# A change to a kernel

A Trainium2 kernel in raw Bass. Each change is traced through the code before it is run; then its result is given, and at the end why.

## The inputs

From the reference program:

~~~python
kernel_name = 'mk_seq_postln_d2_jaxref_r4_633cd6'
~~~

The reference program's inputs, by name, type and shape:

~~~text
L0_attn_x: float32 [4, 1024, 256]
L0_attn_A: float32 [16]
L0_attn_W_b: float32 [16, 256]
L0_attn_b_b: float32 [16]
L0_attn_W_c: float32 [256, 16]
L0_attn_b_c: float32 [256]
L0_attn_D: float32 [256]
L0_attn_W_t: float32 [1, 256]
L0_attn_b_t: float32 [1]
L0_attn_W_o: float32 [256, 256]
L0_attn_b_o: float32 [256]
L0_ffn_Wg: float32 [256, 8]
L0_ffn_W1: float32 [8, 256, 512]
L0_ffn_b1: float32 [8, 512]
L0_ffn_W2: float32 [8, 512, 256]
L0_ffn_b2: float32 [8, 256]
L1_attn_ln_w: float32 [256]
L1_attn_ln_b: float32 [256]
L1_attn_W_qkv: float32 [256, 768]
L1_attn_b_qkv: float32 [768]
L1_attn_W_proj: float32 [256, 256]
L1_attn_b_proj: float32 [256]
L1_ffn_w_gate: float32 [704, 256]
L1_ffn_w_up: float32 [704, 256]
L1_ffn_w_down: float32 [256, 704]
~~~

## The kernel

This version passes the check below. Parts that the changes do not touch are left out, as marked.

~~~python
from contextlib import ExitStack
import numpy as np
import concourse.bass as bass
from concourse import mybir
F32 = mybir.dt.float32
F32R = mybir.dt.float32r
U32 = mybir.dt.uint32
ALU = mybir.AluOpType
ACT = mybir.ActivationFunctionType
AX = mybir.AxisListType
P = 128
B, S, D = 4, 1024, 256
N = 16
TT = S // P
DC = D // P
HALF = 512
NH = S // HALF
E, HID = 8, 512
# ... lines 19 to 23 left out
KT = S // P
STACK = 3 * DH
MROWS = STACK + 2
ROW = 64
LEAD = 12
I = 704
# ... lines 30 to 34 left out
LN_EPS = 1e-5
STEP = float(2 ** 22 + 16)
BIG = 3.0e38
ST = 256
SA = ST // P
TILES = 2 * B * S // ST + E - 1
# ... lines 41 to 44 left out
I32 = mybir.dt.int32
class Flow:
    def __init__(self, sem, per):
        self.sem, self.per, self.seen = sem, per, 0
# ... lines 49 to 56 stand in the diff
    def inc(self, ins, by=1):
        ins.then_inc(self.sem, by)
        self.seen += by
    def wait(self, eng, n):
        eng.wait_ge(self.sem, n)
def transformer(nc, xT, state_cols, WtT, WbT, Wc4, WoT, Dv, bo, sel, Wg, W1, b1, W2, b2, rev,
                lnw_d, lnb_d, Wqkv, bqkv_d, Wproj, bproj, w_gate, w_up, w_down, ident_d, out):
    ctx = ExitStack()
    with ctx:
        def sb(name, shape, dt=F32):
            return ctx.enter_context(nc.sbuf_tensor(name, shape, dt))
        def sem(name):
# ... lines 69 to 85 left out
        X = sb("X", [P, TT, D])
        XT = sb("XT", [P, DC, S])
        st = sb("st", [P, TT, 6])
        mv = sb("mv", [P, TT, 2])
        ve = sb("ve", [P, 2, TT])
        lnv = sb("lnv", [P, 2, TT])
        y0 = sb("y0", [P, 2, TT])
        yt = sb("yt", [P, 2, TT])
        rstd = sb("rstd", [P, 2, TT])
        rt = sb("rt", [P, 6, T2, E])
        r1 = sb("r1", [P, 8, T2])
        rsA = sb("rsA", [P, T2])
# ... lines 98 to 103 stand in the diff
        keep = sb("keep", [P, E * T2])
        count = sb("count", [P, E])
        M2 = sb("M2", [P, E, T2])
        run = sb("run", [P, E * T2])
        rank = sb("rank", [P, E * T2])
        pick = sb("pick", [P, 2, T2, E])
        sv = sb("sv", [P, B, 2, TT])
        svb = sb("svb", [P, 2, TT])
        full = sb("full", [P, E, S * B // ST])
# ... lines 113 to 117 left out
        posb = sb("posb", [P, 2, TT], U32)
# ... lines 119 to 131 left out
        Qs = sb("Qs", [P, NB, S], F32R)
        Ks = sb("Ks", [P, NB, S], F32R)
        Qh = sb("Qh", [P, DC, S], F32R)
        Kh = sb("Kh", [P, DC, S], F32R)
        Ql1 = sb("Ql1", [P, S], F32R)
        Kl1 = sb("Kl1", [P, S], F32R)
        V = sb("V", [P, KT, HEADS, 32])
        Pb = sb("Pb", [P, 2, 4, HALF])
        OT = sb("OT", [P, 4, S])
        MX = sb("MX", [P, 2, 2, TT, 2])
        NM = sb("NM", [P, 2, TT])
        NMs = sb("NMs", [P, 2, 2, TT], F32R)
# ... lines 144 to 150 stand in the diff
        R2 = Vf[:, 0:TT * D].rearrange("p (t d) -> p t d", t=TT)
        Pbf = Pb[:, :, :, :].rearrange("p k g n -> p (k g n)")
        Qhf = Qh[:, :, :].rearrange("p c s -> p (c s)").bitcast(F32)
        Khf = Kh[:, :, :].rearrange("p c s -> p (c s)").bitcast(F32)
        xTb = [v[:, 2 * S * k:2 * S * (k + 1)].rearrange("p (c s) -> p c s", c=DC) for v in (OTf, Pbf) for k in range(2)]
        hh_sb = Kl1[:, :].bitcast(F32)
        aa = Vf[:, 3 * S:4 * S]
        bu = Vf[:, S:2 * S]
        Xa = [X[:, :, :], Qhf.rearrange("p (t d) -> p t d", t=TT)]
        W1t = [Pf[k][:, 0:2 * HID].rearrange("p (c n) -> p c n", c=DC) for k in range(2)]
        W2t = [Pf[k][:, 2 * HID:].rearrange("p (c d) -> p c d", d=D) for k in range(2)]
        Xm = [OTf[:, k * SA * D:(k + 1) * SA * D].rearrange("p (a d) -> p a d", a=SA) for k in range(3)]
        XTm = [OTf[:, (3 + k) * DC * ST:(4 + k) * DC * ST].rearrange("p (c n) -> p c n", c=DC) for k in range(1)]
        HTm = [OTf[:, (2 + k) * HC * ST:(3 + k) * HC * ST].rearrange("p (c n) -> p c n", c=HC) for k in range(2)]
        Ym = [Vf[:, S + k * SA * D:S + (k + 1) * SA * D].rearrange("p (a d) -> p a d", a=SA) for k in range(2)]
        b2t = [Vf[:, 2 * S + k * D:2 * S + (k + 1) * D] for k in range(2)]
        XTm.append(Vf[:, 3 * S:3 * S + DC * ST].rearrange("p (c n) -> p c n", c=DC))
        entry = lambda v, n: v.rearrange("p (n w) -> p n w", n=2 * TT)
        lowhot = [entry(v, P) for v in (OTf[:, 0:2 * S], OTf[:, 2 * S:], Vf[:, 0:2 * S], Vf[:, 2 * S:])]
        highhot = [entry(v[:, 0:2 * TT * COLS], COLS) for v in (
            Khf, XT[:, :, :].rearrange("p c s -> p (c s)"), X[:, :, :].rearrange("p t d -> p (t d)"), Qhf)]
        GT = XT[:, 0, 0:HALF].rearrange("p (c o n) -> p c o n", c=DC, o=DC)
        HmT = XT[:, 1, 0:D].rearrange("p (o n) -> p o n", o=DC)
# ... lines 174 to 183 stand in the diff
        XW = Pf[1][:, TT * D // 2:]
        SGb, Hb, qn_h, qm_h, HQ = (OTf[:, k * I:(k + 1) * I] for k in range(5))
        HT = Pf[1][:, 0:IC * P].rearrange("p (c n) -> p c n", c=IC)
# ... lines 187 to 189 left out
        PS = ctx.enter_context(nc.psum_tensor("PS", [P, 8, HALF], F32))
        def h_dram(name, shape):
            return nc.dram_tensor(name, shape, F32, kind="Internal").ap()
        x_mid = h_dram("x_mid", [B * S, D])
        y_slot = h_dram("y_slot", [TILES * ST, D])
        s_const = sem("s_const")
        s_pro = sem("s_pro")
        s_proA = sem("s_proA")
        s_scan = sem("s_scan")
        s_proT = sem("s_proT")
        s_wq = sem("s_wq")
        s_wld = [sem(f"s_wld{w}") for w in range(3)]
        s_late = sem("s_late")
        s_wqn = sem("s_wqn")
        s_wtr = sem("s_wtr")
        s_wev = sem("s_wev")
        s_one = sem("s_one")
        UN = 2 * TT * 2
# ... lines 208 to 224 stand in the diff
            "tab", "b1", "w1a", "w1b", "w2a", "w2b", "xa", "xb", "xc", "b2a", "b2b", "wgs", "wgc", "gt", "gte", "gw", "hm", "ht", "hte", "hw",
            "tp", "te", "hp", "hr", "yp", "ye", "sta", "stb")}
        spare = {k: sem("s_held_" + k) for k in ("sp", "pool", "act", "dve", "pe")}
        def hold(eng, name):
            eng.sem_inc(spare[name], 1)
# ... lines 230 to 248 left out
        WN = [Khf[0:WP, :].rearrange("p (t k) -> p t k", t=WT),
              XT[:, :, :].rearrange("p c s -> p (c s)")[0:WP, :].rearrange("p (t k) -> p t k", t=WT),
              X[:, :, :].rearrange("p t d -> p (t d)")[:, 0:DC * I].rearrange("p (t k) -> p t k", t=DC)]
        WQ1, WQ2 = Ql1[:, :].bitcast(F32), Kl1[:, :].bitcast(F32)
        turns = []
        for w, wT in enumerate((wgT, wuT)):
# ... lines 255 to 265 left out
        def _(sp):
            def load(dst, src, done=s_const):
                sp.dma_start(dst, src).then_inc(done, 16)
# ... lines 269 to 278 left out
            for b in range(B):
                sp.dma_start(xTb[b], xT.rearrange("(c p) s -> p c s", p=P)[:, :, b * S:(b + 1) * S]).then_inc(s_wq, 16)
# ... lines 281 to 288 left out
            def load_ffn(w, src):
                sp.dma_start(WN[w], src.rearrange("(t p) k -> p t k", p=WP if w < 2 else P)).then_inc(s_wld[w], 16)
            for b in range(B):
                C["xn"].wait(sp, TT * (b + 1))
                C[f"mid{b % 2}"].inc(sp.dma_start(x_mid[b * S:(b + 1) * S, :].rearrange("(t p) d -> p t d", p=P), Xa[b % 2]), by=16)
            C["tab"].wait(sp, 1)
            def load_w1(k):
                e = sp.value_load(tab[0:1, k:k + 1], min_val=0, max_val=E - 1)
                if k >= 2:
                    C["hp"].wait(sp, HC * (k - 1))
                C["w1a" if k % 2 == 0 else "w1b"].inc(sp.dma_start(
                    W1t[k % 2], W1[bass.ds(e, 1), :, :].rearrange("o (c p) n -> p (o c) n", p=P)), by=16)
                return e
            def load_w2(k, e):
                if k >= 2:
                    C["yp"].wait(sp, SA * (k - 1))
                if k == 0:
                    C["ix"].wait(sp, 2)
                C["w2a" if k % 2 == 0 else "w2b"].inc(sp.dma_start(
                    W2t[k % 2], W2[bass.ds(e, 1), :, :].rearrange("o (c p) n -> p (o c) n", p=P)), by=16)
                if k >= 2:
                    C["ye"].wait(sp, k - 1)
                C["b2a" if k % 2 == 0 else "b2b"].inc(sp.dma_start(
                    b2t[k % 2], b2[bass.ds(e, 1), :].to_broadcast([P, D])), by=16)
            def store_y(k):
                C["ye"].wait(sp, k + 1)
                C["sta" if k % 2 == 0 else "stb"].inc(sp.dma_start(
                    y_slot[k * ST:(k + 1) * ST, :].rearrange("(a p) d -> p a d", p=P), Ym[k % 2]), by=16)
            e_now = load_w1(0)
            for k in range(TILES):
# ... lines 319 to 324 left out
                if k in (1, 4, 7):
                    for q in range(2):
                        C[f"mid{q}"].wait(sp, 16 * B // 2)
# ... lines 328 to 330 left out
            sp.wait_ge(s_wev, len(turns))
            sp.wait_ge(s_one, 1)
            for k in range(NB):
                for a in range(2):
                    sp.dma_start(Ks[ROW * a + STACK:ROW * a + MROWS, k, :].bitcast(F32), ones[:, :]).then_inc(s_one, 16)
            with sp.Fori(0, B) as b:
                for p in range(NP):
                    k = p % NB
                    if p == NB:
                        F["qkv"].wait(sp, b, 8)
                    if p >= NB:
                        F["bp"].wait(sp, b, 2 * KT * (p - NB + 1))
                    for dst, high, parts in ((Qs, Qh, (0, 1, 0)), (Ks, Kh, (0, 0, 1))):
                        low = Ql if dst is Qs else Kl
                        if p == 0:
                            F["qkv"].wait(sp, b, 2 if dst is Qs else 4)
                        for a in range(2):
                            h = 2 * p + a
                            c, r = h // CH, (h % CH) * DH
                            hi, lo = high[r:r + DH, c, :].bitcast(F32), low[c][r:r + DH, :].bitcast(F32)
# ... lines 351 to 357 stand in the diff
                                           X[:, :, :]), by=16)
                F["outd"].wait(sp, b, 16)
                sp.sem_inc(F["xfree"].sem, 1)
                F["xfree"].seen += 1
            sp.wait_ge(F["outd"].sem, 16 * B)
        @block.gpsimd
        def _(pool):
# ... lines 365 to 375 left out
            for k in range(TILES):
                if k >= 3:
                    C["tp"].wait(pool, k - 2)
                for a in range(SA):
                    C[("xa", "xb", "xc")[k % 3]].inc(pool.indirect_dma_start(
                        Xm[k % 3][:, a, :], None, x_mid[:, :], bass.IndirectOffsetOnAxis(idx[:, SA * k + a:SA * k + a + 1], 0)), by=16)
# ... lines 382 to 384 left out
            with pool.Fori(0, B) as b:
                F["qsf"].wait(pool, b, 1)
                hold(pool, "pool")
                F["xin"].inc(pool.dma_start(
                    Xin, x_mid.rearrange("(n p) d -> p n d", p=P)[:, bass.ds(b * TT, TT), :]), by=16)
# ... lines 390 to 401 stand in the diff
                    F["sld"].wait(pool, b, turn_slot(p) + 1)
                    if p >= NB:
                        F["bp"].wait(pool, b, 2 * KT * (p - NB + 1))
                    hold(pool, "pool")
                    for a in range(2):
                        for hl in range(2):
                            r, at = ROW * a + STACK + hl, (2 * a + hl) * TT
                            F["mrow"].inc(pool.dma_start(
                                Qs[r:r + 1, p % NB, :].rearrange("o (t q) -> o t q", t=TT).bitcast(F32),
                                MR[at:at + TT, p % 2, :].bitcast(F32)), by=16)
            pool.wait_ge(s_one, 1 + 16 * 2 * NB)
        @block.scalar
        def _(act):
            act.preload_act_table_set("natural_log_exp_and_others")
            act.wait_ge(s_const, N_CONST)
            C["gt"].wait(act, 1)
            C["gte"].inc(act.activation(XT[:, 0, 0:HALF], PS[:, 4, :], ACT.Copy))
            act.wait_ge(s_proT, 1)
            C["hm"].inc(act.activation(Hm, PS[:, 7, 0:D], ACT.Copy))
            act.wait_ge(s_proT, 2)
            act.wait_ge(s_pro, 3)
            act.activation(aa.rearrange('p (h n) -> p h n', h=NH), PS[:, 0:2, :], ACT.Exp, scale=-1.0, bias=cols[:, 6:7]).then_inc(s_proA, 1)
            act.activation(bu.rearrange('p (h n) -> p h n', h=NH), PS[:, 2:4, :], ACT.Identity, bias=cols[:, 2:3]).then_inc(s_proA, 1)
            C["ht"].wait(act, 1)
            C["hte"].inc(act.activation(XT[:, 1, 0:D], PS[:, 6, 0:D], ACT.Copy))
            C["gw"].wait(act, 1)
            C["gw"].inc(act.activation(Gm[:, :, D:DW], PS[:, 5, E:E + DC * E].rearrange("p (c e) -> p c e", c=DC), ACT.Copy))
            C["hw"].wait(act, 1)
            for b in range(B):
                ins = act.activation(Hz[32 * b:32 * b + 32, b, D:DW], PS[32 * b:32 * b + 32, 5, 4 * E:5 * E], ACT.Copy)
            C["hw"].inc(ins)
            act.wait_ge(s_scan, 1)
            act.activation(aa[:, :], aa[:, :], ACT.Exp, scale=cols[:, 0:1]).then_inc(s_proA, 1)
            def normalise(h):
                b, q = h // 2, h // 2 % 2
                C["ve"].wait(act, h + 1)
                C["rs"].inc(act.activation(lnv[:, 0, 0:4], ve[:, 0, 0:4], ACT.Ln))
                C["rs"].wait(act, 2 * h + 1)
                C["rs"].inc(act.activation(y0[:, 0, 0:4], lnv[:, 0, 0:4], ACT.Exp, scale=-0.5))
                C["nm"].wait(act, h + 1)
                if b >= 2 and h % 2 == 0:
                    C[f"mid{q}"].wait(act, 16 * (b // 2))
                for t in range(4):
                    C["xn"].inc(act.activation(Xa[q][:, 4 * (h % 2) + t, :], PS[:, 4 * (h % 2) + t, 0:D], ACT.Identity,
                                               scale=rsA[:, 4 * (h % 4) + t:4 * (h % 4) + t + 1],
                                               bias=nmA[:, 4 * (h % 4) + t:4 * (h % 4) + t + 1]))
            for h in range(2 * B):
                normalise(h)
                if h in (4, 7):
                    C["df"].wait(act, 1 + h // 7)
                    C["ee"].inc(act.activation(r1[:, 5, :], r1[:, 4, :], ACT.Exp))
            act.wait_ge(s_late, N_LATE)
            def x_turned(k):
# ... lines 455 to 457 left out
                C["te"].inc(act.activation(XTm[k % 2], PS[:, 0, :].rearrange("p (c n) -> p c n", c=DC), ACT.Copy))
            x_turned(0)
            C["b1"].wait(act, 1)
            for k in range(TILES):
                if k >= 2:
                    C["yp"].wait(act, SA * (k - 1))
                for hc in range(HC):
                    C["hp"].wait(act, HC * k + hc // 2 * 2 + 2)
                    C["hr"].inc(act.activation(HTm[k % 2][:, hc, :], PS[:, 2 + 2 * (k % 2) + hc // 2, hc % 2 * ST:(hc % 2 + 1) * ST],
                                               ACT.Relu, bias=b1t[:, k, hc:hc + 1]))
                if k + 1 < TILES:
                    x_turned(k + 1)
                if k in w_tile:
                    n = w_tile.index(k)
                    _, dst, rows, width = turns[n]
                    act.wait_ge(s_wtr, n + 1)
                    act.activation(dst, PS[0:rows, 1, 0:width], ACT.Copy).then_inc(s_wev, 1)
# ... lines 475 to 490 stand in the diff
                        F["trp"].wait(act, b, base + u + 1)
                        dst = XT[:, c, th * HALF:(th + 1) * HALF]
                        if scale is None:
                            ins = act.activation(dst, PS[:, u, :], ACT.Copy)
                        else:
# ... lines 496 to 504 stand in the diff
                    c, w, th = u // 4, (u % 4) // 2, u % 2
# ... lines 506 to 519 stand in the diff
                            n = 2 * (KT * p + kt) + qh
                            F["bp"].wait(act, b, n + 1)
                            if n >= 4:
                                F["pv"].wait(act, b, (n - 4) // 2 + 1)
                            F["ex"].inc(act.activation(Pb[:, kt % 2, 2 * qh:2 * qh + 2, :],
                                                       PS[:, 2 * qh:2 * qh + 2, :], ACT.Exp, scale=0.25))
                        if kt == 0 and p > 0:
                            evac_o(p - 1)
                evac_o(NP - 1)
                for n in range(TT):
                    t = tile_of(n)
                    F["mp"].wait(act, b, n + 1)
                    for c in range(DC):
# ... lines 533 to 541 stand in the diff
                        F["xt"].inc(act.activation(XT[:, c, th * HALF:(th + 1) * HALF], PS[:, 4 * th + c, :], ACT.Copy))
                turned_half(0)
                act.preload_act_table_set("silu_and_others")
                def silu(t):
                    F["gup"].wait(act, b, t + 1)
                    if t:
                        F["hh"].wait(act, b, t)
                    F["sg"].inc(act.activation(SGb.rearrange("p (a n) -> p a n", a=2), PS[:, 0:2, 0:IH], ACT.Silu))
                silu(0)
                turned_half(1)
# ... lines 552 to 567 stand in the diff
            for b in range(B):
                for c in range(DC):
                    pe.matmul(PS[32 * b:32 * b + 32, 7, 0:D], wc_sb[:, c, :], wo_sb[:, c, :], start=(c == 0), stop=False)
                ins = pe.matmul(PS[32 * b:32 * b + 32, 7, 0:D], sel_sb[:, :], bo_sb[:, :], start=False, stop=True)
# ... lines 572 to 581 left out
            for m, w in enumerate((wt_sb, wb_sb)):
# ... lines 583 to 606 left out
            def state_out(h):
# ... lines 608 to 610 left out
                for q in range(4):
                    if h >= 2:
                        C["xn"].wait(pe, 4 * (h - 2) + q + 1)
# ... lines 614 to 621 left out
            def ranks(g):
                h = 4 + 2 * g
                C["mk"].wait(pe, g + 1)
                C["xn"].wait(pe, 4 * h + 2)
# ... lines 626 to 644 left out
            def x_turn(k):
                pe.wait_ge(C[("xa", "xb", "xc")[k % 3]].sem, 16 * SA * (k // 3 + 1))
# ... lines 647 to 652 left out
            def first_layer(k):
                C["te"].wait(pe, k + 1)
                pe.wait_ge(C["w1a" if k % 2 == 0 else "w1b"].sem, 16 * (k // 2 + 1))
# ... lines 656 to 663 left out
            def second_layer(k):
                C["hr"].wait(pe, HC * (k + 1))
                pe.wait_ge(C["w2a" if k % 2 == 0 else "w2b"].sem, 16 * (k // 2 + 1))
# ... lines 667 to 674 left out
            for k in range(TILES):
# ... lines 676 to 680 left out
                if k in w_tile:
# ... lines 682 to 685 left out
                    for p0, p1, at, src, w in turns[n][0]:
                        ins = pe.transpose(PS[p0:p1, 1, at:at + w], src, ident[0:w, 0:w])
# ... lines 688 to 690 left out
            with pe.Fori(0, B) as b:
                def turn(src, base, wait):
                    for u in range(4):
                        c, th = u // 2, u % 2
                        for q in range(4):
                            t = 4 * th + q
                            if c == 0 and wait is not None:
                                F["zn"].wait(pe, b, wait + t + 1)
                            ins = pe.transpose(PS[:, u, q * P:(q + 1) * P], src[:, t, c * P:(c + 1) * P], ident[:, :])
                        F["trp"].inc(ins)
                turn(ZN, 0, 0)
                F["xt"].wait(pe, b, 4)
# ... lines 703 to 710 left out
                def values(t):
                    if t >= 2:
                        F["vv"].wait(pe, b, t - 1)
                    for kc in range(DC):
                        ins = pe.matmul(PS[:, 7 - 4 * (t % 2), 0:D], XT[:, kc, t * P:(t + 1) * P], wqkv[:, kc, 2 * D:3 * D],
                                        start=(kc == 0), stop=(kc == DC - 1))
                    F["vp"].inc(ins)
                def score_max(n):
# ... lines 719 to 725 left out
                    rows = slice(ROW * a, ROW * a + STACK)
# ... lines 727 to 744 left out
                def transposed_scores(p, kt, qh):
# ... lines 746 to 748 left out
                    for a in range(2):
                        rows = slice(ROW * a, ROW * a + MROWS)
# ... lines 751 to 753 left out
                def weigh(m):
                    p, kt = m // KT, m % KT
                    if kt == 0 and p:
                        F["ov"].wait(pe, b, p)
# ... lines 758 to 771 left out
                F["vm"].wait(pe, b, 1)
                maxima(UN + LEAD)
                for m in range(NP * KT):
# ... lines 775 to 777 left out
                    ahead = UN + LEAD + 4 * m
# ... lines 779 to 786 left out
                F["ov"].wait(pe, b, NP)
# ... lines 788 to 842 left out
                F["xt"].wait(pe, b, 6)
                gate_up(0)
                turn_half(1)
                F["xt"].wait(pe, b, 8)
# ... lines 847 to 858 left out
        def _(dve):
# ... lines 860 to 899 left out
            def norm(h):
# ... lines 901 to 907 left out
                C["ve"].inc(dve.tensor_scalar(ve[:, 0, 0:4], mv[:, 0:4, 1], LN_EPS, None, ALU.add))
                C["lc"].inc(dve.tensor_copy(rt[:, 0, 4 * (h % 4):4 * (h % 4) + 4, :], PS[:, 4 * (h % 2):4 * (h % 2) + 4, D:DW]))
                C["rs"].wait(dve, 2 * h + 2)
# ... lines 911 to 915 left out
                C["nm"].inc(dve.scalar_tensor_tensor(nmA[:, 4 * (h % 4):4 * (h % 4) + 4], mv[:, 0:4, 0], -1.0, r, ALU.mult, ALU.mult))
# ... lines 917 to 921 left out
            def choose(g):
# ... lines 923 to 934 left out
                pro(dve.tensor_tensor(one(4), one(1), one(0), ALU.subtract))
                C["df"].inc(dve.tensor_tensor(one(4), one(4), rsA[:, :], ALU.mult))
            def place(g):
                C["rk"].wait(dve, g + 1)
                pro(dve.tensor_tensor_scan(run[:, :], keep[:, :], PS[:, 1, DW:DW + E * T2], 0.0, ALU.mult, ALU.add))
                C["rd"].inc(dve.tensor_tensor(rank[:, :], PS[:, 0, DW:DW + E * T2], run[:, :], ALU.add))
                C["rd"].wait(dve, g + 1)
                pro(dve.tensor_tensor(et(rank), et(rank), count[:, :].unsqueeze(2).to_broadcast([P, E, T2]), ALU.add))
                pro(dve.tensor_tensor(count[:, :], count[:, :], et(run)[:, :, T2 - 1], ALU.add))
                for k in range(2):
                    pro(dve.tensor_tensor(pick[:, k, :, :], et(rank).rearrange("p e t -> p t e"), a(4 + k), ALU.mult))
                bb = slice(2 * g, 2 * g + 2)
                for k in range(2):
                    pro(dve.tensor_copy(which[:, bb, k, :], one(2 + k).rearrange("p (b t) -> p b t", t=TT)))
                    pro(dve.tensor_reduce(posr[:, bb, k, :], pick[:, k, :, :].rearrange("p (b t) e -> p b t e", t=TT), AX.X, ALU.add))
# ... lines 950 to 952 left out
                if g == 0:
                    dve.sem_inc(C["lw"].sem, 1)
                    C["lw"].seen += 1
            def weights(g):
                C["ee"].wait(dve, g + 1)
                bb = slice(2 * g, 2 * g + 2)
                w = lambda k: one(k).rearrange("p (b t) -> p b t", t=TT)
                pro(dve.tensor_scalar(one(6), one(5), 1.0, None, ALU.add))
                pro(dve.reciprocal(sv[:, bb, 0, :], w(6)))
                pro(dve.tensor_tensor(sv[:, bb, 1, :], w(5), sv[:, bb, 0, :], ALU.mult))
# ... lines 963 to 968 left out
            def high_hot(b):
# ... lines 970 to 972 left out
                C["ah"].inc(dve.tensor_tensor(highhot[b], lane[:, 0:COLS].unsqueeze(1).to_broadcast([P, n, COLS]),
                                              high[:, b, :, :].rearrange("p k t -> p (k t)").unsqueeze(2).to_broadcast([P, n, COLS]),
# ... lines 975 to 988 left out
            ke = lambda v: v.unsqueeze(1).to_broadcast([P, TILES, E])
            kk = lane[:, 0:TILES].unsqueeze(2).to_broadcast([P, TILES, E])
            NB16 = S * B // ST
            pro(dve.tensor_tensor(full[:, :, :], count[:, :].unsqueeze(2).to_broadcast([P, E, NB16]),
                                  bounds[:, :].unsqueeze(1).to_broadcast([P, E, NB16]), ALU.is_gt))
            pro(dve.tensor_reduce(tiles_of[:, :], full[:, :, :], AX.X, ALU.add))
            pro(dve.tensor_tensor_scan(upto[:, :], ones_sq[:, 0:E], tiles_of[:, :], 0.0, ALU.mult, ALU.add))
            pro(dve.tensor_tensor(shift[:, :], upto[:, :], tiles_of[:, :], ALU.subtract))
            pro(dve.tensor_scalar(shift[:, :], shift[:, :], float(ST), None, ALU.mult))
            entries = B * 2 * TT
            te = lambda v: v.unsqueeze(1).to_broadcast([P, entries, E])
            wide = rt[:, 0:entries * E // (T2 * E), :, :].rearrange("p k t e -> p (k t) e")
            flat = lambda v: v[:, :, :, :].rearrange("p b k t -> p (b k t)")
            pro(dve.tensor_tensor(wide, flat(which).unsqueeze(2).to_broadcast([P, entries, E]), te(rev_sb[:, 0, :]), ALU.is_equal))
            pro(dve.tensor_tensor(wide, wide, te(shift[:, :]), ALU.mult))
            pro(dve.tensor_reduce(flat(which), wide, AX.X, ALU.add))
            pro(dve.tensor_tensor(flat(posr), flat(posr), flat(which), ALU.add))
            pro(dve.tensor_copy(flat(posy), flat(posr)))
            C["py"].seen += 1
            dve.sem_inc(C["py"].sem, 1)
# ... lines 1009 to 1012 left out
            pro(dve.tensor_reduce(tv[:, :], past[:, :, 0:E - 1], AX.X, ALU.add))
            pro(dve.tensor_copy(tab[:, :], tv[0:1, :]))
            dve.sem_inc(C["tab"].sem, 1)
# ... lines 1016 to 1020 left out
            pro(dve.tensor_tensor(hot[:, :, 1:E - 1], past[:, :, 0:E - 2], past[:, :, 1:E - 1], ALU.subtract))
            pro(dve.tensor_scalar(hot[:, :, 0], past[:, :, 0], -1.0, 1.0, ALU.mult, ALU.add))
# ... lines 1023 to 1025 left out
            for e in range(E):
                dst = tmp1 if e else b1t
                pro(dve.tensor_tensor(dst[:, :, :], hot[:, :, e].unsqueeze(2).to_broadcast([P, TILES, HC]),
                                      b1_sb[:, e * HC:(e + 1) * HC].unsqueeze(1).to_broadcast([P, TILES, HC]), ALU.mult))
                if e:
                    pro(dve.tensor_tensor(b1t[:, :, :], b1t[:, :, :], tmp1[:, :, :], ALU.add))
            dve.sem_inc(C["b1"].sem, 1)
            def quant(src, parts, n, dst, xn, m):
                nb = n // BLK
                v3 = lambda t: t.rearrange("p (k w) -> p k w", w=BLK)
                bc = lambda t: t[0:parts, 0:nb].unsqueeze(2).to_broadcast([parts, nb, BLK])
                yield dve.tensor_reduce(qmx[0:parts, 0:nb], v3(src), AX.X, ALU.max, apply_absolute_value=True)
# ... lines 1038 to 1040 left out
                yield dve.tensor_tensor(v3(xn), v3(src), bc(qin), ALU.mult)
                yield dve.tensor_scalar(m.bitcast(U32), xn.bitcast(U32), 0x7FFFFFFF, None, ALU.bitwise_and)
                yield dve.tensor_scalar(m, m, 1.0, STEP, ALU.max, ALU.mult)
                yield dve.tensor_tensor(xn, xn, m, ALU.add)
                yield dve.tensor_tensor(xn, xn, m, ALU.subtract)
                yield dve.tensor_tensor(v3(dst), v3(xn), bc(qsc), ALU.mult)
# ... lines 1047 to 1058 left out
            for k in range(TILES):
# ... lines 1060 to 1062 left out
                dve.wait_ge(C["b2a" if k % 2 == 0 else "b2b"].sem, 16 * (k // 2 + 1))
                if k >= 2:
                    dve.wait_ge(C["sta" if k % 2 == 0 else "stb"].sem, 16 * (k // 2))
                C["ye"].inc(dve.tensor_tensor(Ym[k % 2], PS[:, 6 + k % 2, :].rearrange("p (a d) -> p a d", a=SA),
                                              b2t[k % 2].unsqueeze(1).to_broadcast([P, SA, D]), ALU.add))
# ... lines 1068 to 1119 stand in the diff
                    hi, lo = ((Kh, Kl) if w else (Qh, Ql))
                    sl = slice(th * HALF, (th + 1) * HALF)
                    F["qkv"].inc(dve.scalar_tensor_tensor(lo[c][:, sl], PS[:, u % 4, :], bqkv[:, w * DC + c:w * DC + c + 1],
                                                          hi[:, c, sl].bitcast(F32), ALU.add, ALU.subtract))
                    F["qkv"].wait(dve, b, u + 1)
                def row_maxima(lo, hi):
                    for n in range(lo, hi):
# ... lines 1127 to 1130 left out
                        F["sld"].inc(dve.tensor_reduce(MX[:, p % 2, a, t, kh:kh + 1], PS[:, slot_bank(i), :], AX.X, ALU.max))
                def negated_maxima(p):
                    F["sld"].wait(dve, b, unit_slot(UN * (p + 1) - 1) + 1)
                    link(dve.tensor_reduce(NM[:, :, :], MX[:, p % 2, :, :, :], AX.X, ALU.max, negate=True))
                    link(dve.tensor_copy(NMs[:, :, 0, :], NM[:, :, :]))
                    F["nms"].inc(dve.tensor_tensor(NMs[:, :, 1, :], NM[:, :, :], NMs[:, :, 0, :].bitcast(F32), ALU.subtract))
# ... lines 1137 to 1148 left out
                    if p + 1 < NP:
                        row_maxima(UN * (p + 1) + 4, UN * (p + 2))
                def proj_add(n):
                    t = tile_of(n)
# ... lines 1153 to 1158 stand in the diff
                    F["dp"].wait(dve, b, t + 1)
                    F["dr"].inc(dve.tensor_tensor(R2[:, t, :], PS[:, 6 + t % 2, 0:D], X[:, t, :], ALU.add))
                for n in range(TT):
                    i, qh = n // 2, n % 2
# ... lines 1163 to 1166 left out
                    link(dve.reciprocal(rc[:, qh, :], heads[:, :, qh, DH]))
                    if n >= 2:
                        F["mp"].wait(dve, b, n - 1)
                    F["on"].inc(dve.tensor_tensor(ON[n % 2].rearrange("p (h d) -> p h d", d=DH), heads[:, :, qh, 0:DH],
                                                  rc[:, qh, :].unsqueeze(2).to_broadcast([P, HEADS, DH]), ALU.mult))
                    if n >= 2:
                        proj_add(n - 2)
# ... lines 1174 to 1184 stand in the diff
                    for q, ins in enumerate(quant(Xf[:, sl], P, n, XQ[:, sl], XW, XQ[:, sl])):
                        if q < 9:
                            link(ins)
                        else:
                            F["xq"].inc(ins)
                for t in range(TT):
                    F["sg"].wait(dve, b, t + 1)
# ... lines 1192 to 1198 stand in the diff
                        ffn_add(t - 2)
                    for q, ins in enumerate(quant(Hb, P, I, HQ, qn_h, qm_h)):
                        if q < 9:
                            link(ins)
                            if q == 8 and t:
# ... lines 1204 to 1215 stand in the diff
           L1_ffn_w_gate, L1_ffn_w_up, L1_ffn_w_down):
    import concourse.bacc as bacc
    from concourse.bass_utils import run_bass_kernel_spmd
# ... lines 1219 to 1222 left out
    first = np.tile(np.concatenate([zeros(N), np.ones(N, np.float32)]), B)
    arrays = dict(
        xT=f(L0_attn_x).reshape(B * S, D).T,
        state_cols=np.stack([pad(L0_attn_A), pad(L0_attn_b_t), pad(L0_attn_b_b), first], 1),
# ... lines 1227 to 1253 left out
    out = nc.dram_tensor("out", (B * S, D), F32, kind="ExternalOutput").ap()
    transformer(nc, out=out, **handles)
    r = run_bass_kernel_spmd(nc, [arrays], core_ids=[0])
    return r.results[0]["out"].reshape(B, S, D)
~~~

## The check

Each version is built for the chip and then run in the instruction-level simulator with its race detector on. The run must end, and the outputs must be finite and agree with the reference within bounds. A version can fail by a data race, a semaphore race, a deadlock, NaN or inf, wrong values, a read of memory that it has not written, or a refusal by the build. The simulator fills memory that was never written with NaN and refuses most reads of bytes that still belong to an earlier tile. The race detector takes semaphore waits and drains, with what follows from them, as order. Queue order serves between TensorE's matmuls and transposes, except in the row-tile case below; on another engine it does not order a compute instruction's write after an earlier compute instruction's read, whatever the distance. It also counts as data races, when nothing orders them, two engines on one PSUM bank and 32-partition quadrant, reads included; two matmuls from different row tiles of one tiling mode into one bank and quadrant; and two Pool instructions in which different Q7 cores both read or both write the same 16 partitions, the cores being counted from each operand's start partition. A wait on an engine's compute instruction covers its earlier compute instructions. Most reads of SBUF or PSUM bytes last written under another tensor's name are refused, padding included.

## Change 1, to the kernel above

~~~diff
--- before.py
+++ after.py
@@ -49,8 +49,8 @@
     def inc(self, ins, times=1, by=1):
         ins.then_inc(self.sem, by)
         self.seen += times * by
-    def wait(self, eng, b, n):
-        eng.wait_ge(self.sem, b * self.per + n)
+    def wait(self, eng, b, n, ahead=0):
+        eng.wait_ge(self.sem, b * self.per + (ahead * self.per + n))
 class Count:
     def __init__(self, sem):
         self.sem, self.seen = sem, 0
@@ -98,6 +98,12 @@
         nmA = sb("nmA", [P, T2])
         wgc = sb("wgc", [P, DC, E])
         nmr = sb("nmr", [P, 2, TT])
+        vl = sb("vl", [P, TT])
+        ll = sb("ll", [P, TT])
+        yl = sb("yl", [P, TT])
+        tl = sb("tl", [P, TT])
+        rl = sb("rl", [P, TT])
+        nl = sb("nl", [P, TT])
         below = sb("below", [P, P])
         ones_sq = sb("ones_sq", [P, P])
         bounds = sb("bounds", [P, S * B // ST])
@@ -144,7 +150,6 @@
         MR = sb("MR", [4 * TT, 2, P], F32R)
         ones = sb("ones", [2, S])
         rc = sb("rc", [P, 2, HEADS])
-        R = OT[:, 0:2, :].rearrange("p g s -> p (g s)").rearrange("p (t d) -> p t d", t=TT)
         Vf = V[:, :, :, :].rearrange("p k h c -> p (k h c)")
         OTf = OT[:, :, :].rearrange("p g s -> p (g s)")
         Pf = [Pb[:, k, :, :].rearrange("p g n -> p (g n)") for k in range(2)]
@@ -174,10 +179,10 @@
         Hm = XT[:, 1, D:2 * D]
         Xin = Vf[:, 2 * S:4 * S].rearrange("p (t d) -> p t d", t=TT)
         Y1, Y2 = (v.rearrange("p (t d) -> p t d", t=TT) for v in (Qhf, Khf))
+        R, ZN = Xin, Y2
         OP = OTf.rearrange("p (u n) -> p u n", u=NP)
         Ql = [OT[:, 3, :], Ql1[:, :]]
         Kl = [OT[:, 2, :], Kl1[:, :]]
-        ZN = OTf[:, 2 * S:4 * S].rearrange("p (t d) -> p t d", t=TT)
         ON = [Pb[:, k, 0, 0:D] for k in range(2)]
         MT = XT
         XQ = Pf[0]
@@ -208,17 +213,18 @@
         SLOTS = NP * UN + NP
         STK = 16 * 12
         flows = dict(
-            **{f"gat{g}": 16 * 4 for g in range(4)}, xin=16, cp=1, svc=1, y1=TT, y2=TT,
-            ve=3, rs=6, nm=3, zn=TT, xn=TT * 2, xd=TT, vm=1, trp=4 + 4, xt=4 + 4,
+            **{f"gat{g}": 16 * 4 for g in range(4)}, xin=16, cp=1, svc=1, y1=2 * TT, y3=TT // 2, y2=TT // 2,
+            ve=1, rs=2, nm=1, vel=2, rsl=4, nml=2, zn=TT, xn=TT, xa=TT, xd=TT, vm=1, trp=4 + 4, xt=4 + 4,
             qkp=8, qka=8, qkv=8, vp=TT, vv=TT, **{f"stk{k}": NP // NB * STK for k in range(NB)}, mrow=16 * 4 * NP,
             slp=SLOTS, sld=SLOTS, nms=NP,
             bp=2 * KT * NP, ex=2 * KT * NP, pv=KT * NP, ov=NP,
             op=TT // 2, on=TT, mp=TT, mt=TT, pr=TT, rr=TT,
             xq=2, gup=TT, sg=TT, hh=TT, hq=TT, htp=TT, htv=TT, dp=TT, dr=TT,
-            outd=16, xfree=1, qsf=1, chain=0,
+            outd=16, xfree=1, qsf=1, ahead=0, chain=0,
         )
         F = {k: Flow(sem("f_" + k), v) for k, v in flows.items()}
-        CHAIN = 136
+        CHAIN, AHEAD = 130, 9
+        F["ahead"].per = AHEAD
         F["chain"].per = CHAIN
         C = {k: Count(sem("c_" + k)) for k in (
             "l0", "ve", "rs", "nm", "xn", "lc", "rd", "df", "ee", "mk", "rk", "ah", "lw", "lh", "ix", "py", "mid0", "mid1",
@@ -351,7 +357,7 @@
                             for row, part in enumerate(parts):
                                 at = ROW * a + row * DH
                                 F[f"stk{k}"].inc(sp.dma_start(dst[at:at + DH, k, :].bitcast(F32), lo if part else hi), by=16)
-                F["xn"].wait(sp, b, 2 * TT)
+                F["xa"].wait(sp, b, TT)
                 F["xd"].wait(sp, b, TT)
                 hold(sp, "sp")
                 F["outd"].inc(sp.dma_start(out.rearrange("(n p) d -> p n d", p=P)[:, bass.ds(b * TT, TT), :],
@@ -390,12 +396,31 @@
                 F["cp"].inc(pool.tensor_copy(posb[:, :, :], posy[:, bass.ds(b, 1), :, :].rearrange("p o k t -> p (o k) t")))
                 F["cp"].wait(pool, b, 1)
                 hold(pool, "pool")
-                for t in range(TT):
-                    for k, dst in enumerate((Y1, Y2)):
-                        F[f"gat{t // 2}"].inc(pool.indirect_dma_start(
-                            dst[:, t, :], None, y_slot[:, :], bass.IndirectOffsetOnAxis(posb[:, k, t:t + 1], 0)), by=16)
-                F["y2"].wait(pool, b, TT)
-                F["zn"].wait(pool, b, 1)
+                F["svc"].inc(pool.tensor_copy(svb[:, :, :], sv[:, bass.ds(b, 1), :, :].rearrange("p o k t -> p (o k) t")))
+                def combine(g):
+                    F["svc"].wait(pool, b, 1)
+                    F["xin"].wait(pool, b, 16)
+                    F[f"gat{g}"].wait(pool, b, 64)
+                    hold(pool, "pool")
+                    for t in (2 * g, 2 * g + 1):
+                        for k, y in enumerate((Y1, Y2)):
+                            F["y1"].inc(pool.tensor_scalar(y[:, t, :], y[:, t, :], svb[:, k, t:t + 1], None, ALU.mult))
+                    F["y1"].wait(pool, b, 4 * g + 4)
+                    hold(pool, "pool")
+                    rows = slice(2 * g, 2 * g + 2)
+                    F["y3"].inc(pool.tensor_tensor(Y1[:, rows, :], Y1[:, rows, :], Y2[:, rows, :], ALU.add))
+                    F["y3"].wait(pool, b, g + 1)
+                    hold(pool, "pool")
+                    F["y2"].inc(pool.tensor_tensor(R[:, rows, :], Y1[:, rows, :], Xin[:, rows, :], ALU.add))
+                for g in range(TT // 2):
+                    for t in (2 * g, 2 * g + 1):
+                        for k, dst in enumerate((Y1, Y2)):
+                            F[f"gat{g}"].inc(pool.indirect_dma_start(
+                                dst[:, t, :], None, y_slot[:, :], bass.IndirectOffsetOnAxis(posb[:, k, t:t + 1], 0)), by=16)
+                    if g:
+                        combine(g - 1)
+                combine(TT // 2 - 1)
+                F["xn"].wait(pool, b, TT)
                 hold(pool, "pool")
                 F["vm"].inc(pool.memset(V[:, :, :, DH:32], 1.0))
                 for p in range(NP):
@@ -475,16 +500,25 @@
             def evac_o(p):
                 F["pv"].wait(act, b, KT * (p + 1))
                 F["ov"].inc(act.activation(OP[:, p, :], PS[:, 7, :], ACT.Copy))
-            with act.Fori(0, B) as b:
-                def ln_root(i, w):
-                    F["ve"].wait(act, b, i + 1)
-                    F["rs"].inc(act.activation(lnv[:, 0:w, :], ve[:, 0:w, :], ACT.Ln))
-                    F["rs"].wait(act, b, 2 * i + 1)
-                    F["rs"].inc(act.activation(y0[:, 0:w, :], lnv[:, 0:w, :], ACT.Exp, scale=-0.5))
-                    F["nm"].wait(act, b, i + 1)
-                def scaled(dst, src, w, t):
-                    return act.activation(dst[:, t, :], src[:, t, :], ACT.Identity, scale=rstd[:, w, t:t + 1],
-                                          bias=nmr[:, w, t:t + 1])
+            def ahead_norm(b, ahead):
+                F["ve"].wait(act, b, 1, ahead)
+                F["rs"].inc(act.activation(lnv[:, :, :], ve[:, :, :], ACT.Ln))
+                F["rs"].wait(act, b, 1, ahead)
+                F["rs"].inc(act.activation(y0[:, :, :], lnv[:, :, :], ACT.Exp, scale=-0.5))
+                F["nm"].wait(act, b, 1, ahead)
+                hold(act, "act")
+                for t in range(TT):
+                    F["zn"].inc(act.activation(ZN[:, t, :], R[:, t, :], ACT.Identity, scale=rstd[:, 1, t:t + 1], bias=nmr[:, 1, t:t + 1]))
+            def sequence(b, more):
+                def late_norm(i):
+                    F["vel"].wait(act, b, i + 1)
+                    F["rsl"].inc(act.activation(ll[:, :], vl[:, :], ACT.Ln))
+                    F["rsl"].wait(act, b, 2 * i + 1)
+                    F["rsl"].inc(act.activation(yl[:, :], ll[:, :], ACT.Exp, scale=-0.5))
+                    F["nml"].wait(act, b, i + 1)
+                    hold(act, "act")
+                    for t in range(TT // 2, TT):
+                        F["xa"].inc(act.activation(X[:, t, :], R2[:, t, :], ACT.Identity, scale=rl[:, t:t + 1], bias=nl[:, t:t + 1]))
                 def turned(base, scale=None):
                     for u in range(4):
                         c, th = u // 2, u % 2
@@ -496,9 +530,6 @@
                             ins = act.activation(dst, PS[:, u, :], ACT.Identity, scale=lnw[:, c:c + 1],
                                                  bias=lnb[:, c:c + 1])
                         F["xt"].inc(ins)
-                ln_root(0, 2)
-                for t in range(TT):
-                    F["zn"].inc(scaled(ZN, R, 1, t))
                 turned(0, scale=True)
                 for u in range(8):
                     F["qkp"].wait(act, b, u + 1)
@@ -506,14 +537,14 @@
                     dst = (Kh if w else Qh)[:, c, th * HALF:(th + 1) * HALF]
                     F["qka"].inc(act.activation(dst, PS[:, u % 4, :], ACT.Identity,
                                                 bias=bqkv[:, w * DC + c:w * DC + c + 1]))
+                F["xfree"].wait(act, b, 1)
+                hold(act, "act")
+                for t in range(TT):
+                    F["xn"].inc(act.activation(X[:, t, :], R[:, t, :], ACT.Identity, scale=rstd[:, 0, t:t + 1], bias=nmr[:, 0, t:t + 1]))
                 for t in range(TT):
                     F["vp"].wait(act, b, t + 1)
                     F["vv"].inc(act.activation(V[:, t, :, 0:DH], PS[:, 7 - 4 * (t % 2), 0:D].rearrange("p (h d) -> p h d", d=DH),
                                                ACT.Copy))
-                F["xfree"].wait(act, b, 1)
-                hold(act, "act")
-                for t in range(TT):
-                    F["xn"].inc(scaled(X, R, 0, t))
                 for p in range(NP):
                     for kt in range(KT):
                         for qh in range(2):
@@ -533,9 +564,7 @@
                         ins = act.activation(MT[:, c, t * P:(t + 1) * P], PS[:, 4 + n % 2, c * P:(c + 1) * P],
                                              ACT.Identity, bias=bqkv[:, 2 * DC + c:2 * DC + c + 1])
                     F["mt"].inc(ins)
-                ln_root(1, 1)
-                for t in range(TT // 2, TT):
-                    F["xn"].inc(scaled(X, R2, 0, t))
+                late_norm(0)
                 def turned_half(th):
                     for c in range(DC):
                         F["trp"].wait(act, b, 4 + 2 * th + c + 1)
@@ -552,16 +581,21 @@
                 for t in range(TT):
                     if t + 1 < TT:
                         silu(t + 1)
+                    else:
+                        act.preload_act_table_set("natural_log_exp_and_others")
                     F["htp"].wait(act, b, t + 1)
                     if t:
                         F["dp"].wait(act, b, t)
                     act.activation(HT[:, 0:4, :], PS[:, 4, :].rearrange("p (c n) -> p c n", c=4), ACT.Copy)
                     act.activation(HT[:, 4, :], PS[:, 5, 0:P], ACT.Copy)
                     F["htv"].inc(act.activation(HT[0:I - 5 * P, 5, :], PS[0:I - 5 * P, 5, P:2 * P], ACT.Copy))
-                act.preload_act_table_set("natural_log_exp_and_others")
-                ln_root(2, 1)
-                for t in range(TT // 2, TT):
-                    F["xn"].inc(scaled(X, R2, 0, t))
+                if more:
+                    ahead_norm(b, 1)
+                late_norm(1)
+            ahead_norm(0, 0)
+            with act.Fori(0, B - 1) as b:
+                sequence(b, True)
+            sequence(B - 1, False)
         @block.tensor
         def _(pe):
             pe.wait_ge(s_const, N_CONST)
@@ -1068,52 +1102,55 @@
             dve.wait_ge(s_wev, len(turns))
             dve.sem_inc(F["qsf"].sem, 1)
             dve.sem_inc(F["xfree"].sem, 1)
-            with dve.Fori(0, B) as b:
+            def row_statistics(src, rows, link):
+                for t in rows:
+                    ins = dve.bn_stats(st[:, t, :], src[:, t, :])
+                link(ins)
+                hold(dve, "dve")
+                for t in rows:
+                    ins = dve.bn_aggr(mv[:, t, :], st[:, t, :])
+                link(ins)
+            def linked(b, flow, count, ahead=0):
+                def link(ins):
+                    count[0] += 1
+                    F[flow].inc(ins)
+                    F[flow].wait(dve, b, count[0], ahead)
+                return link
+            def ahead_statistics(b, ahead, link, rows):
+                F["y2"].wait(dve, b, (rows[-1] + 1) // 2, ahead)
+                hold(dve, "dve")
+                row_statistics(R, rows, link)
+            def ahead_norm(b, ahead, link):
+                link(dve.tensor_scalar(ve[:, 1, :], mv[:, :, 1], 1.0 + LN_EPS, LN_EPS * LN_EPS, ALU.mult, ALU.add))
+                F["ve"].inc(dve.tensor_scalar(ve[:, 0, :], mv[:, :, 1], LN_EPS, None, ALU.add))
+                F["rs"].wait(dve, b, 2, ahead)
+                link(dve.tensor_tensor(yt[:, :, :], y0[:, :, :], y0[:, :, :], ALU.mult))
+                link(dve.tensor_tensor(yt[:, :, :], yt[:, :, :], ve[:, :, :], ALU.mult))
+                link(dve.tensor_scalar(yt[:, :, :], yt[:, :, :], -0.5, 1.5, ALU.mult, ALU.add))
+                link(dve.tensor_tensor(rstd[:, :, :], yt[:, :, :], y0[:, :, :], ALU.mult))
+                F["nm"].inc(dve.scalar_tensor_tensor(nmr[:, :, :], mv[:, :, 0].unsqueeze(1).to_broadcast([P, 2, TT]), -1.0,
+                                                     rstd[:, :, :], ALU.mult, ALU.mult))
+            halves = (range(0, TT // 2), range(TT // 2, TT))
+            def sequence(b, more):
                 links = [0]
-                def link(ins):
-                    links[0] += 1
-                    F["chain"].inc(ins)
-                    F["chain"].wait(dve, b, links[0])
-                def statistics(src, ready):
-                    for t in range(TT):
-                        if ready:
-                            ready(t)
-                        ins = dve.bn_stats(st[:, t, :], src[:, t, :])
-                        if t % 4 == 3:
-                            link(ins)
-                            hold(dve, "dve")
-                            for q in range(t - 3, t + 1):
-                                ins = dve.bn_aggr(mv[:, q, :], st[:, q, :])
-                    link(ins)
-                def layer_norm(i, src, ready, w=1):
-                    statistics(src, ready)
-                    if w == 2:
-                        link(dve.tensor_scalar(ve[:, 1, :], mv[:, :, 1], 1.0 + LN_EPS, LN_EPS * LN_EPS, ALU.mult, ALU.add))
-                    F["ve"].inc(dve.tensor_scalar(ve[:, 0, :], mv[:, :, 1], LN_EPS, None, ALU.add))
-                    F["rs"].wait(dve, b, 2 * i + 2)
+                link = linked(b, "chain", links)
+                steps = [0]
+                step = linked(b, "ahead", steps, 1)
+                def layer_norm(i, src):
+                    for rows in halves:
+                        row_statistics(src, rows, link)
+                    F["vel"].inc(dve.tensor_scalar(vl[:, :], mv[:, :, 1], LN_EPS, None, ALU.add))
+                    F["rsl"].wait(dve, b, 2 * i + 2)
                     if i:
-                        F["xn"].wait(dve, b, TT // 2 * (i + 1))
-                    link(dve.tensor_tensor(yt[:, 0:w, :], y0[:, 0:w, :], y0[:, 0:w, :], ALU.mult))
-                    link(dve.tensor_tensor(yt[:, 0:w, :], yt[:, 0:w, :], ve[:, 0:w, :], ALU.mult))
-                    link(dve.tensor_scalar(yt[:, 0:w, :], yt[:, 0:w, :], -0.5, 1.5, ALU.mult, ALU.add))
-                    link(dve.tensor_tensor(rstd[:, 0:w, :], yt[:, 0:w, :], y0[:, 0:w, :], ALU.mult))
-                    F["nm"].inc(dve.scalar_tensor_tensor(nmr[:, 0:w, :], mv[:, :, 0].unsqueeze(1).to_broadcast([P, w, TT]), -1.0,
-                                                         rstd[:, 0:w, :], ALU.mult, ALU.mult))
-                    if i:
-                        for t in range(TT // 2):
-                            F["xd"].inc(dve.tensor_scalar(X[:, t, :], src[:, t, :], mv[:, t, 0:1], rstd[:, 0, t:t + 1],
-                                                          ALU.subtract, ALU.mult))
-                F["svc"].inc(dve.tensor_copy(svb[:, :, :], sv[:, bass.ds(b, 1), :, :].rearrange("p o k t -> p (o k) t")))
-                F["svc"].wait(dve, b, 1)
-                F["xin"].wait(dve, b, 16)
-                for t in range(TT):
-                    if t % 2 == 0:
-                        F[f"gat{t // 2}"].wait(dve, b, 64)
-                    F["y1"].inc(dve.scalar_tensor_tensor(R[:, t, :], Y1[:, t, :], svb[:, 0, t:t + 1], Xin[:, t, :], ALU.mult, ALU.add))
-                for t in range(TT):
-                    F["y1"].wait(dve, b, t + 1)
-                    F["y2"].inc(dve.scalar_tensor_tensor(R[:, t, :], Y2[:, t, :], svb[:, 1, t:t + 1], R[:, t, :], ALU.mult, ALU.add))
-                layer_norm(0, R, lambda t: F["y2"].wait(dve, b, t + 1), 2)
+                        F["xa"].wait(dve, b, TT // 2)
+                    link(dve.tensor_tensor(tl[:, :], yl[:, :], yl[:, :], ALU.mult))
+                    link(dve.tensor_tensor(tl[:, :], tl[:, :], vl[:, :], ALU.mult))
+                    link(dve.tensor_scalar(tl[:, :], tl[:, :], -0.5, 1.5, ALU.mult, ALU.add))
+                    link(dve.tensor_tensor(rl[:, :], tl[:, :], yl[:, :], ALU.mult))
+                    F["nml"].inc(dve.scalar_tensor_tensor(nl[:, :], mv[:, :, 0], -1.0, rl[:, :], ALU.mult, ALU.mult))
+                    for t in range(TT // 2):
+                        F["xd"].inc(dve.tensor_scalar(X[:, t, :], src[:, t, :], mv[:, t, 0:1], rl[:, t:t + 1],
+                                                      ALU.subtract, ALU.mult))
                 for u in range(8):
                     c, w, th = u // 4, (u % 4) // 2, u % 2
                     F["qka"].wait(dve, b, u + 1)
@@ -1153,6 +1190,7 @@
                     F["pr"].wait(dve, b, n + 1)
                     if n == 0:
                         F["xn"].wait(dve, b, TT)
+                        hold(dve, "dve")
                     F["rr"].inc(dve.scalar_tensor_tensor(R2[:, t, :], X[:, t, :], 2.0, PS[:, 6 + n % 2, 0:D],
                                                          ALU.mult, ALU.add))
                 def ffn_add(t):
@@ -1174,11 +1212,11 @@
                 proj_add(TT - 2)
                 proj_add(TT - 1)
                 F["rr"].wait(dve, b, TT)
-                layer_norm(1, R2, None)
+                layer_norm(0, R2)
                 Xf = X[:, :, :].rearrange("p t d -> p (t d)")
                 n = TT * D // 2
                 for h in range(2):
-                    (F["xn"] if h else F["xd"]).wait(dve, b, TT // 2 * (1 + 2 * h))
+                    (F["xa"] if h else F["xd"]).wait(dve, b, TT // 2)
                     sl = slice(h * n, (h + 1) * n)
                     if h:
                         F["xq"].wait(dve, b, h)
@@ -1192,7 +1230,7 @@
                     F["hh"].inc(dve.tensor_tensor(Hb.rearrange("p (a n) -> p a n", a=2), PS[:, 2:4, 0:IH],
                                                   SGb.rearrange("p (a n) -> p a n", a=2), ALU.mult))
                     F["hh"].wait(dve, b, t + 1)
-                    if t == 1:
+                    if t == 1 and more:
                         dve.sem_inc(F["qsf"].sem, 1)
                         F["qsf"].seen += 1
                     if t >= 2:
@@ -1204,12 +1242,25 @@
                                 F["htp"].wait(dve, b, t)
                         else:
                             F["hq"].inc(ins)
+                    if more and t >= TT - 2:
+                        ahead_statistics(b, 1, step, halves[t - TT + 2])
+                if more:
+                    ahead_norm(b, 1, step)
                 ffn_add(TT - 2)
                 ffn_add(TT - 1)
                 F["dr"].wait(dve, b, TT)
-                layer_norm(2, R2, None)
-                assert links[0] == CHAIN
-        assert all(f.seen == f.per for f in F.values())
+                layer_norm(1, R2)
+                assert links[0] == CHAIN, links
+                assert not more or steps[0] == AHEAD, steps
+            first = [0]
+            step = linked(0, "ahead", first)
+            for rows in halves:
+                ahead_statistics(0, 0, step, rows)
+            ahead_norm(0, 0, step)
+            with dve.Fori(0, B - 1) as b:
+                sequence(b, True)
+            sequence(B - 1, False)
+        assert all(f.seen in (f.per, 2 * f.per) for f in F.values())
 def kernel(L0_attn_x, L0_attn_A, L0_attn_W_b, L0_attn_b_b, L0_attn_W_c, L0_attn_b_c, L0_attn_D, L0_attn_W_t,
            L0_attn_b_t, L0_attn_W_o, L0_attn_b_o, L0_ffn_Wg, L0_ffn_W1, L0_ffn_b1, L0_ffn_W2, L0_ffn_b2,
            L1_attn_ln_w, L1_attn_ln_b, L1_attn_W_qkv, L1_attn_b_qkv, L1_attn_W_proj, L1_attn_b_proj,
~~~

### Trace

1. The hunks, in order.
   - `Flow.wait` gains `ahead`.
   - New tiles `vl, ll, yl, tl, rl, nl`, each `[P, TT]`.
   - `R` moves from OT[:,0:2] to `Xin` (Vf[2S:4S]); `ZN` moves from OTf[2S:4S] to `Y2` (Khf).
   - Flow table: `y1`=16, `y3`=4, `y2`=4; `ve/rs/nm`=1/2/1; `vel/rsl/nml`=2/4/2; `xn`=8; `xa`=8; `ahead`=9; CHAIN 130.
   - SP waits `xa` in place of `xn` 2*TT.
   - Pool takes the `svb` copy and the weighted sum, and waits `xn` before the memset of V.
   - ACT: `ahead_norm` and `late_norm`, with `xn` moved before `vv`; one call ahead, a Fori of B-1, then a last sequence.
   - DVE: the same split, with statistics for b+1 taken at t=6 and 7 of the FFN.
   - The closing assert accepts per or twice per.

2. Do the build-time counts hold? Each `layer_norm` now links 2 halves × 2 + 4 = 8, so 16 in all. The old three came to 8+7+7 = 22, and 136-22+16 = 130. The ahead links are 4+1+4 = 9. `sequence` is traced twice on ACT and DVE, so their flows reach 2*per. `ve, rs, nm, zn, ahead` are traced once in `sequence(b, True)` and once for the first norm, again 2*per. `qsf` is seen once. Pool and SP flows are seen once: `y1` 4 groups × 4 = 16, `y3` 4, `y2` 4, `svc` 1, `gat{g}` 4×16 = 64. The asserts hold.

3. Semaphore values. With b=0 and ahead 1, DVE waits `y2` at 0*4+(4+2)=6 for rows 0-3 and 8 for rows 4-7. Pool's iteration 1 raises `y2` from 4 to 8. With b=2, 2*4+4+4 = 16 is the final count. `ve` ahead for b=2 is 4, reached by one first call plus three in the loop. `qsf` gets one prologue increment plus three, and Pool waits 1..4. All match.

4. Pool's weighted sum. `combine(g)` waits `svc`, `xin` and the full `gat{g}`, multiplies Y1 and Y2 in place, waits `y1` 4g+4, adds into Y1, waits `y3` g+1, then writes `R` over Xin. Every read follows a waited write. All operands are SBUF from partition 0, so the Q7 cores keep their own partitions. The scalar `svb[:, k, t:t+1]` is a [P,1] fp32 operand. No PSUM is named, which the Trainium skill forbids to GpSimd.

5. Are the bytes gathered early still in use? Pool starts b+1 after `qsf` at t==1 of the FFN. Qh and Kh fed the stack DMAs and the qkv step, all consumed before the last pair's scores. Vf[2S:4S] is V, read up to the last `ov`; R2 is Vf[0:2S], with TT*D = 2048 = 2S, so it is disjoint from Xin. The FFN scratch is in OTf and Pb, which R and ZN no longer touch.

6. ZN over Y2. ACT writes ZN after `nm`; DVE reached `nm` through `y2` 4, and each `y2` instruction follows its waited `y3`, the last reader of Y2. PE transposes ZN after `zn`. ACT then overwrites Kh in `qka` only after `qkp`, behind `trp` and `xt`. Closed.

7. R lies inside V, so can V be overwritten before R is read? Pool's memset waits `xn` TT, whose ACT instructions follow the ZN reads and the statistics. ACT itself writes V rows 4-7 (Vf 2048..4095) in `vv` after its own `xn` reads, and queue order does not cover that. But PE's `values(t)` has `F["vv"].wait(pe, b, t - 1)`; for t=2 that is vv 1, which covers all earlier ACT work including `xn`. ACT's fourth-row write waits vp 5, issued after that wait. Rows 0-3 do not overlap R; they overlap R2, whose readers ended before SP's `xa`, `xd` and `outd` waits raised `xfree`, which ACT now waits before `vv`. Ordered.

8. Statistics buffers. `mv` and `st` serve both norms. `nmr` reads `mv` without a link, and then `layer_norm(1)` rewrites it. Between them stands `F["dr"].wait(dve, b, TT)` on later DVE instructions, which covers the read. The `xd` reads of `mv` in `layer_norm(0)` are waited by `F["xd"].wait` at h=0, before t=6. After `layer_norm(1)`, the next sequence's qkv waits cover its `xd` reads.

9. `rl` and `nl`: for i=1 DVE waits `xa` 4, so ACT has read them. For i=0 of the next sequence DVE waited `xn` TT, later in ACT's order than `late_norm(1)`. `vl` is protected by `rsl`, `yl` and `ll` by `vel`. `rstd` and `nmr` for b+1 are written after DVE waited `xn` of b, and ZN of b is older still. All six new tiles are written before they are read.

10. Early PE start, PSUM. After `zn` of b+1, PE writes banks 0-3. Silu reads of banks 0-1 precede `zn` on ACT. `hh` reads of banks 2-3 precede `nm` on DVE. `ffn_add(6)` and `ffn_add(7)` on banks 6 and 7 come after `ahead_norm` on DVE and may still be pending. Could `values(0)` in bank 7 meet them? The qk products use four banks for eight units, so unit 4 needs qkv 1, an instruction behind both `ffn_add`s. The qk waits on lines 703 to 710 are left out; bank reuse rests on them and the diff leaves them alone.

11. Deadlock. At t=6 DVE waits on Pool, which needs only `qsf` and DMAs. At `ahead_norm` DVE waits `rs` from ACT, which needs htp 8 and dp 7; dp 7 needs `ffn_add(4)` done, run at t=6. DVE's remaining adds are not needed. ACT's `late_norm(1)` needs `vel`, which DVE issues after `dr`, with no wait on ACT except `rs`, met earlier. `xn` of b+1 waits `xfree` from SP, which needs `xa`, `xd` and the store of b, all earlier. No cycle appears.

12. Tables and values. `natural_log_exp_and_others` is loaded after silu(7), issued at t=6; Copy and Identity remain, as fillers of every set by the Trainium skill. The sum Y1*s1+Y2*s2+Xin is unchanged apart from rounding order. ZN keeps index 1 of `rstd` and X index 0. Space grows by a few hundred bytes per partition.

13. Forecast: no fault is met on the printed lines. The riskiest new access is ACT's `vv` write into V rows holding R, which `F["vv"].wait(pe, b, t - 1)` in `values` closes. The residue of doubt lies in the left-out PE and DVE lines.

Verdict before the run: it passes the check (chance of passing: 81 in 100).

### Result

The version failed with a data race.

~~~text
PsumBankConflict: PSUM bank conflict (core 0): Activation READ(PS) and the earlier PE WRITE(PS) both use PSUM bank 7, partitions 0-31, and nothing orders them: the earlier instruction is PE instruction #4470 and engine Activation is only synchronized with PE instructions through #4468.
Prior Instruction I-6066 :  PE Matmult wait:S[f_ex]>=R[PE_tmp_6056] out=[dt.float32@PS_set+3584:[[4096, 32], [1, 512]]] in=[dt.float32@Pb_set+2048:[[4096, 128], [1, 512]], dt.float32@V_set+3584:[[4096, 128], [1, 32]]] start_tensor_calc=False stop_tensor_calc=True tile_size=(128, 32) tile_position=(0, 0) 
Current Instruction I-3488 : ACT Activation wait:S[f_pv]>=R[Activation_tmp_3485] out=[dt.float32@OT_set:[[4096, 128], [1, 512]]] in=[dt.float32@PS_set+3584:[[4096, 128], [1, 512]], 0, 1, 0] func=ActivationFunctionType.Copy  update:S[f_ov]++1
~~~

## Trying a fix

The Activation read of PS bank 7 (I-3488, into OT: `evac_o(0)`) is synchronized only through PE #4468. PE #4470 is the stopping matmul into partitions 0-31, with V offset 3584, so kt 7. `evac_o` should wait `pv` at b*64+8. It is defined outside `sequence`, so its `b` is the variable bound by `with act.Fori(0, B - 1) as b`, not the parameter. In `sequence(B - 1, False)` it is still the loop's register, as the message's register-held bound fits. If that register keeps the last iteration's 2, the bound is 136 instead of 200, long met, and the softmax waits reach only `pv` 7 of the sequence. The added `def sequence(b, more):` set this off. A repair can bind `evac_o` to the parameter; moving it inside leaves both calls unchanged. No other printed helper slips this way.

~~~diff
--- before.py
+++ after.py
@@ -498,7 +498,4 @@
                     act.wait_ge(s_wtr, n + 1)
                     act.activation(dst, PS[0:rows, 1, 0:width], ACT.Copy).then_inc(s_wev, 1)
-            def evac_o(p):
-                F["pv"].wait(act, b, KT * (p + 1))
-                F["ov"].inc(act.activation(OP[:, p, :], PS[:, 7, :], ACT.Copy))
             def ahead_norm(b, ahead):
                 F["ve"].wait(act, b, 1, ahead)
@@ -511,4 +508,7 @@
                     F["zn"].inc(act.activation(ZN[:, t, :], R[:, t, :], ACT.Identity, scale=rstd[:, 1, t:t + 1], bias=nmr[:, 1, t:t + 1]))
             def sequence(b, more):
+                def evac_o(p):
+                    F["pv"].wait(act, b, KT * (p + 1))
+                    F["ov"].inc(act.activation(OP[:, p, :], PS[:, 7, :], ACT.Copy))
                 def late_norm(i):
                     F["vel"].wait(act, b, i + 1)
~~~

In the last sequence `evac_o` now waits `pv` at 192+8*(p+1), so each copy follows the eighth accumulation of its pass. The three looped sequences keep their bounds. The patch adds no instruction, count or byte. What remains is a second fault hidden by the early stop in the last sequence, or one resting on left-out PE lines; the printed reuse of V, Kh and the statistics tiles appears ordered. Chance of passing: 86 in 100.

The patched version passed the check.

The run confirms that binding `evac_o` to the parameter orders the bank 7 reads, and that no second fault shows; the patched version was not run on a chip. It does not print the value that the register held after the loop. The PE lines that raise `pv` are left out; that its eighth count of a pass comes with kt 7 is read from `KT * (p + 1)` and the flow table. The patch cures the fault: it corrects the wait in the last call and adds no wait, and it gives up nothing. Passing `b` to `evac_o` as an argument at both calls would serve too.

## Why change 1 failed

A Python helper takes a free name from the scope in which it is defined, not from the function that calls it; this comes from the code's scoping. Before the change `with act.Fori(0, B) as b:` enclosed every call. On a chip, by the Trainium skill's PSUM page, a PE write and a ScalarE read in one bank and quadrant at the same time raise `PSUM_COLLISION` and can give wrong data.

The trace in hindsight. Step 3 ended "All match" after checking only `y2`, `ve` and `qsf`. No step visited `F["pv"].wait(act, b, KT * (p + 1))` in `evac_o`, an unchanged context line directly above the rewritten block. No step asked which `b` the helpers called by `sequence(b, more)` use. The diff shows it: `def evac_o(p):` stands outside `sequence`, while `late_norm` and `turned` stand inside it.

Step 13 named as the riskiest an access that the patched version leaves as it is and that passes. It was wrong that no fault shows on the printed lines and that the doubt lies in the left-out PE and DVE lines: the faulty ACT lines are printed. The count sums (130, 9, `y2` 6 and 8) recount correctly, but build-time `seen` totals cannot see the value that a wait uses. Step 7's "fourth-row write" means row index 4, the fifth.

To carry over. When a loop body becomes a function called again after the loop, look up each helper it calls for loop variables taken from an outer scope, and compute that helper's wait for the call outside the loop.
